# A change to a kernel

A Trainium2 kernel in raw Bass. Each change is traced through the code before it is run; then its result is given, and at the end why.

## The inputs

From the reference program:

~~~python
kernel_name = 'mk_conv_preact_d4_conv_nhwc128_r2_d8515e'
~~~

The reference program's inputs, by name, type and shape:

~~~text
x: float32 [1, 256, 256, 64]
L0_conv_Wa1: float32 [64, 16]
L0_conv_ba1: float32 [16]
L0_conv_Wa2: float32 [64, 16]
L0_conv_ba2: float32 [16]
L0_conv_Wb1: float32 [64, 16]
L0_conv_bb1: float32 [16]
L0_conv_Wb2: float32 [64, 16]
L0_conv_bb2: float32 [16]
L0_conv_ln2_g: float32 [16]
L0_conv_ln2_b: float32 [16]
L0_conv_Wg: float32 [64, 64]
L0_conv_bg: float32 [64]
L0_conv_Wz: float32 [16, 64]
L0_conv_bz: float32 [64]
L1_conv_mask: float32 [1, 256, 256]
L1_conv_pi_w: float32 [64, 64]
L1_conv_gi_w: float32 [64, 64]
L1_conv_pi_b: float32 [64]
L1_conv_gi_b: float32 [64]
L1_conv_po_w: float32 [64, 32]
L1_conv_go_w: float32 [64, 32]
L1_conv_po_b: float32 [64]
L1_conv_go_b: float32 [64]
L1_conv_ni_w: float32 [64]
L1_conv_ni_b: float32 [64]
L1_conv_no_w: float32 [32]
L1_conv_no_b: float32 [32]
L2_conv_norm_in_w: float32 [64]
L2_conv_norm_in_b: float32 [64]
L2_conv_g_in_w: float32 [128, 64]
L2_conv_p_in_w: float32 [128, 64]
L2_conv_g_out_w: float32 [64, 64]
L2_conv_norm_out_w: float32 [64]
L2_conv_norm_out_b: float32 [64]
L2_conv_p_out_w: float32 [64, 64]
L3_conv_src_mask: float32 [1, 256]
L3_conv_norm_scale: float32 [64]
L3_conv_norm_bias: float32 [64]
L3_conv_W_left: float32 [64, 64]
L3_conv_b_left: float32 [64]
L3_conv_W_right: float32 [64, 64]
L3_conv_b_right: float32 [64]
L3_conv_W_lgate: float32 [64, 64]
L3_conv_b_lgate: float32 [64]
L3_conv_W_rgate: float32 [64, 64]
L3_conv_b_rgate: float32 [64]
L3_conv_W_ogate: float32 [64, 64]
L3_conv_b_ogate: float32 [64]
L3_conv_out_norm_scale: float32 [64]
L3_conv_out_norm_bias: float32 [64]
L3_conv_W_out: float32 [64, 64]
L3_conv_b_out: float32 [64]
~~~

## The kernel

This version passes the check below. Parts that the changes do not touch are left out, as marked.

~~~python
from contextlib import ExitStack
import numpy as np
import concourse.bass as bass
from concourse import mybir
F32 = mybir.dt.float32
BF16 = mybir.dt.bfloat16
ALU = mybir.AluOpType
ACT = mybir.ActivationFunctionType
ds = bass.ds
P = 128
N = 256
C = 64
HALF = N * N // 2
T = 512
NT = HALF // T
JP = 16
SETS = {1: 4, 2: 4, 4: 2}
PITCH = HALF + 1024
# ... lines 19 to 24 left out
SEL = {1: 0, 2: JP, 4: JP + SETS[2]}
# ... lines 26 to 29 left out
    for at, n in ((K_C64, 64), (K_C32, 32), (K_C16, 16)):
# ... lines 31 to 35 left out
    for nq, at in SEL.items():
# ... lines 37 to 48 left out
def known(eng, value):
    return value if isinstance(value, int) else eng.snap(value)
def at_least(eng, sem, value):
    if not isinstance(value, int) or value > 0:
        eng.wait_ge(sem, value)
# ... lines 54 to 65 left out
WEIGHTS = RAW + ["zc"]
SLOT = {name: n for n, name in enumerate(WEIGHTS)}
SLOT["center"] = SLOT["w12"]
VECTORS = ["b12", "bg", "bz", "ln2_g", "ln2_b",
# ... lines 70 to 73 left out
VEC = {name: n for n, name in enumerate(VECTORS)}
FOLDS = [([f"wz{q}" for q in range(4)], ["bz"] * 4, "ln2_g", "ln2_b", K_C16),
# ... lines 76 to 81 left out
BIAS = {name: n for n, (name, _, _) in enumerate(FOLDED)}
# ... lines 83 to 85 left out
class Core:
    def __init__(self, nc, ctx, ins, out):
# ... lines 88 to 91 left out
        self.xT = sb("xT", [P, HALF])
        self.w = sb("w", [P, len(WEIGHTS), P])
        self.ident = sb("ident", [P, P])
# ... lines 95 to 98 left out
        self.sel = sb("sel", [P, NSEL, P], BF16)
        self.vec = sb("vec", [P, len(VECTORS)])
        self.bias = sb("bias", [P, len(FOLDED)])
# ... lines 102 to 104 left out
        self.bank = [ctx.enter_context(nc.psum_tensor(f"bank{n}", [P, T], F32)) for n in range(8)]
        self.hid_d = nc.dram_tensor("hidden_rows", (2 * P, PITCH), F32).ap()
        self.z_d = nc.dram_tensor("z_rows", (P, PITCH), F32).ap()
        self.gate_d = nc.dram_tensor("gate_rows", (P, PITCH), F32).ap()
        self.rstd_d = nc.dram_tensor("rstd_parts", (3, 2 * HALF), BF16).ap()
    def area(self, shape, at, dt=F32):
# ... lines 111 to 121 left out
    def sems(self, phase, names):
# ... lines 123 to 149 left out
        for name, raw, at in (("g2", "g_in_w", 0), ("p2", "p_in_w", 0), ("go2", "g_out_w", h * C),
                              ("pout", "p_out_w", h * C)):
            put(name, h * C, at, ins[f"L2_conv_{raw}"].T)
        for name, raw, at in (("g3", "lgate", 0), ("g3", "rgate", C), ("p3", "left", 0), ("p3", "right", C),
                              ("go3", "ogate", h * C), ("wout", "out", h * C)):
            put(name, h * C, at, ins[f"L3_conv_W_{raw}"])
    return w
def vector_layout(ins):
# ... lines 158 to 162 left out
    layer = {**dict.fromkeys(VECTORS[1:5], "L0"), **dict.fromkeys(VECTORS[5:13], "L1"),
             **dict.fromkeys(VECTORS[13:17], "L2"), **dict.fromkeys(VECTORS[17:], "L3")}
    for name, l in layer.items():
        sides = {"b_gates": ("b_lgate", "b_rgate"), "b_values": ("b_left", "b_right")}.get(name, (name,))
        raw = np.concatenate([ins[f"{l}_conv_{side}"] for side in sides])
        v[:, VEC[name]] = np.tile(raw, P // raw.shape[0])
    return v
def load_weights(core):
    nc, ins, bank = core.nc, core.ins, core.bank
    consts, at = core.area([K_ALL], 0)
    zc_t, at = core.area([P], at)
    w = lambda name: core.w[:, SLOT[name], :]
    col = lambda name: core.vec[:, VEC[name]:VEC[name] + 1]
    def columns(names, first=0, last=None):
        at = SLOT[names[0]]
        return core.w[:, at + first:at + (last or len(names)), :].rearrange("p n m -> p (n m)")
    cuts = [(n, a, min(a + 4, len(f[0]))) for n, f in enumerate(FOLDS) for a in range(0, len(f[0]), 4)]
    with ExitStack() as ctx:
        landed, placed, zc_made, bias_mm, bias_sb, turned, scaled, centred, kept = core.sems(
            "prep", "landed placed zc_made bias_mm bias_sb turned scaled centred kept")
        block = ctx.enter_context(nc.Block())
        @block.sync
        def _(sp):
            sp.dma_start(core.w[:, 0:len(RAW), :], ins["weights"]).then_inc(landed, 16)
            sp.dma_start(core.vec[:, :], ins["vectors"]).then_inc(landed, 16)
        @block.tensor
        def _(pe):
            pe.wait_ge(landed, 48)
            for n, (name, _, shift) in enumerate(FOLDED):
                rows = slice(0, C if name in STACKED else P)
                mm = pe.matmul(bank[0][:, n:n + 1], w(name)[rows, :], col(shift)[rows, :], start=True, stop=True)
# ... lines 194 to 196 left out
            for n, (f, first, last) in enumerate(cuts):
                names, centre = FOLDS[f][0], FOLDS[f][4]
# ... lines 199 to 217 left out
            dve.tensor_copy(w("zc"), bank[1][:, 0:P]).then_inc(placed, 1)
            dve.tensor_copy(core.sel[:, :, :].rearrange("p a b -> p (a b)"), consts[:, K_SEL:K_ALL]).then_inc(placed, 1)
        @block.scalar
        def _(act):
            act.dma_start(consts, ins["constants"]).then_inc(landed, 16)
            act.wait_ge(landed, 48)
            for dst, at, n in ((core.ident, K_ID, P), (core.c64, K_C64, P), (core.grp, K_GRP, P),
                               (core.summer, K_SUM, 2 * WIN), (core.cols, K_EPS5, 3)):
                nc.scalar.copy(dst[:, :], consts[:, at:at + n]).then_inc(placed, 1)
            for n, (f, first, last) in enumerate(cuts):
                act.wait_ge(centred, n + 1)
                nc.scalar.copy(columns(FOLDS[f][0], first, last), bank[2 + n % 4][:, 0:(last - first) * P]
                               ).then_inc(kept, 1)
def enter(core):
    nc, bank = core.nc, core.bank
    KC = 8
    x = core.ins["x"].rearrange("a (h p) (n k) c -> (a n) p h k c", h=2, k=KC)
    loads = N // KC
    xin, at = core.area([4, 2 * KC * C], 0)
    xpix, at = core.area([4, KC * 2 * C], at)
    xT = core.xT[:, :].rearrange("q (p k) -> q p k", k=N)
    with ExitStack() as ctx:
        paired_v, paired_a, turned, kept, counted = core.sems("enter", "paired_v paired_a turned kept counted")
        landed = core.sems("enter", "in0 in1 in2 in3")
        block = ctx.enter_context(nc.Block())
# ... lines 243 to 260 left out
        def _(sp):
            def load(i, b):
                n_at = known(sp, 4 * i + b)
                if not isinstance(i, int):
                    sem, value = pairs(i, b)
                    sp.wait_ge(sem, value - 2)
                for h in range(2):
                    sp.dma_start(xin[:, b, h * KC * C:(h + 1) * KC * C],
                                 x[ds(n_at, 1), :, h, :, :].rearrange("a p k c -> p (a k c)")
                                 ).then_inc(landed[b], 16)
            each_load(sp.Fori, load)
        @block.tensor
        def _(pe):
            def turn(i, b):
                sem, value = pairs(i, b)
                pe.wait_ge(sem, value)
                for half in range(2):
                    at_least(pe, kept, 8 * i + 2 * b + half - 7)
                    for k in range(4):
                        at = (4 * half + k) * P
                        mm = pe.transpose(bank[2 * b + half][:, k * P:(k + 1) * P], xpix[:, b, at:at + P],
                                          core.ident[:, :])
                    mm.then_inc(turned, 1)
            each_load(pe.Fori, turn)
        @block.vector
        def _(dve):
# ... lines 287 to 292 left out
            def load(i, b):
                if b % 2 == 0:
                    pair(dve, nc.vector.tensor_copy, i, b)
                if two_behind(i, b):
                    count(*two_behind(i, b))
# ... lines 298 to 301 left out
        def _(act):
            def keep(i, b):
                for half in range(2):
                    t = 8 * i + 2 * b + half
                    act.wait_ge(counted, t + 1)
                    nc.scalar.copy(xT[:, :, ds(4 * t, 4)],
                                   bank[2 * b + half][:, :].rearrange("q (k p) -> q p k", p=P)).then_inc(kept, 1)
            def load(i, b):
                if b % 2:
                    pair(act, nc.scalar.copy, i, b)
                if two_behind(i, b):
                    keep(*two_behind(i, b))
# ... lines 314 to 317 left out
    nc, bank = core.nc, core.bank
# ... lines 319 to 324 left out
        block = ctx.enter_context(nc.Block())
# ... lines 326 to 353 left out
        def _(pool):
            pool.wait_ge(dve_s, 5)
            pool.tensor_tensor(r, gvar, core.cols[:, 2:3], ALU.pow).then_inc(pow_s, 1)
        @block.tensor
        def _(pe):
            pe.wait_ge(dve_s, 1)
            pe.matmul(bank[0][:, 0:1], core.grp[:, :], mean_var[:, 0:1], start=True, stop=True).then_inc(pe_s, 1)
            pe.wait_ge(dve_s, 4)
            pe.matmul(bank[1][:, 0:1], core.grp[:, :], spread, start=True, stop=True).then_inc(pe_s, 1)
            pe.wait_ge(dve_s, 6)
            if layer == 0:
                pe.matmul(bank[2][:, 0:1], w("w12"), b, start=True, stop=True).then_inc(pe_s, 1)
                pe.matmul(bank[3][:, 0:1], w("wg"), b, start=True, stop=True).then_inc(pe_s, 1)
            else:
                pe.matmul(bank[2][:, 0:1], core.c64[:, :], b, start=True, stop=True).then_inc(pe_s, 1)
    return b12, bg, ub, gmean
def project0(core, b12):
    nc, bank, xT = core.nc, core.bank, core.xT
    first, at = core.area([4, T], 0)
    prod, at = core.area([4, T], at)
    hid, at = core.area([4, T], at)
    wst = core.w[:, SLOT["w12"], :]
    dst = core.hid_d[0:64, 0:HALF].rearrange("q (n s t) -> n q s t", s=8, t=T)
# ... lines 377 to 382 left out
    with ExitStack() as ctx:
        mm, one, two, act_s = core.sems("proj0", "mm one two act")
        stored = core.sems("proj0", "st0 st1 st2 st3")
        block = ctx.enter_context(nc.Block())
        @block.tensor
        def _(pe):
            def pair(p, b):
                for k in range(2):
                    t = 2 * p + k
                    at_least(pe, two, t - 3)
                    pe.matmul(bank[2 * (b % 2) + k][:, :], wst, xT[:, ds(t * T, T)], start=True,
                              stop=True).then_inc(mm, 1)
            each_pair(pe.Fori, pair)
        @block.scalar
        def _(act):
            def factors(p, b):
                for k in range(2):
                    t, f = 2 * p + k, 2 * (b % 2) + k
                    act.wait_ge(mm, t + 1)
                    at_least(act, two, t - 3)
                    nc.scalar.activation(first[0:64, f, :], bank[f][0:64, :], ACT.Identity,
                                         bias=b12[0:64, :]).then_inc(one, 1)
            def sigmoid(p, b):
                act.wait_ge(two, 2 * p + 2)
                at_least(act, stored[b], 8 * (p - b))
                nc.scalar.activation(hid[:, b, :], prod[:, b, :], ACT.Sigmoid).then_inc(act_s, 1)
            def pair(p, b):
                factors(p, b)
                if not (isinstance(p, int) and p == 0):
                    sigmoid(p - 1, (b - 1) % 4)
            each_pair(act.Fori, pair)
            sigmoid(NT // 2 - 1, 3)
        @block.vector
        def _(dve):
            def pair(p, b):
                for k in range(2):
                    f = 2 * (b % 2) + k
                    dve.wait_ge(one, 2 * p + k + 1)
                    at_least(dve, act_s, p - 3)
                    dve.scalar_tensor_tensor(out=prod[64 * k:64 * k + 64, b, :], in0=bank[f][64:128, :],
                                             scalar=b12[64:128, :], in1=first[0:64, f, :], op0=ALU.add,
                                             op1=ALU.mult).then_inc(two, 1)
            each_pair(dve.Fori, pair)
        @block.sync
        def _(sp):
            with sp.Fori(0, NT // 8) as i:
                for b in range(4):
                    i_at = known(sp, i)
                    sp.wait_ge(act_s, 4 * i + b + 1)
                    for k in range(2):
                        sp.dma_start(dst[ds(i_at, 1), :, 2 * b + k, :].rearrange("a q t -> q (a t)"),
                                     hid[64 * k:64 * k + 64, b, :]).then_inc(stored[b], 16)
            for s in stored:
                sp.wait_ge(s, 32 * (NT // 8))
def project(core, layer, gate_w, value_w, ogate_w, ub, gmean):
    nc, bank, xT = core.nc, core.bank, core.xT
    stacked = ogate_w is not None
    NV = 2 if stacked else 1
    NG = 3 if stacked else 1
    STEP = 2 * NG
    H = 8
    LEAD = 3
    U, STAT = [bank[0], bank[1], bank[4], bank[5]], [bank[2], bank[6]]
    FAC = [bank[3], bank[2]]
    GB = [bank[4], bank[5], bank[0], bank[1]] if stacked else [bank[4], bank[5]]
    VB = bank[6:8] if stacked else [bank[6], bank[7], bank[0], bank[1]]
    h, at = core.area([H, T], 0)
    sq = h
    sd, at = core.area([T], at)
    rec, at = core.area([T], at)
    rest, at = core.area([T], at)
    three, at = core.area([3, T], at, BF16)
    parts, at = core.area([2, NT // JP, T], at, BF16)
    res, at = core.area([4, NG * T], at)
    groups = NT // JP
    eps = core.cols[:, 1:2] if layer == 3 else core.cols[:, 0:1]
    w = lambda name: core.w[:, SLOT[name], :]
# ... lines 460 to 466 stand in the diff
        with loop(1, groups - 1) as g:
            for j in range(0, JP, 2):
                body(g, j)
        for j in range(0, JP, 2):
            body(groups - 1, j)
    def exists(t):
        return not isinstance(t, int) or t < NT
    with ExitStack() as ctx:
        (u_mm, sq_sb, sum_mm, sd_sb, rec_sb, split, fac_mm, h_sb, gate_mm, val_mm, gate_sb, val_sb, zeroed) = core.sems(
            f"proj{layer}", "u_mm sq_sb sum_mm sd_sb rec_sb split fac_mm h_sb gate_mm val_mm gate_sb val_sb zeroed")
        parts_in = core.sems(f"proj{layer}", "parts0 parts1")
        stored = core.sems(f"proj{layer}", "st0 st1 st2 st3")
        block = ctx.enter_context(nc.Block())
        @block.tensor
        def _(pe):
            def two_tiles(outs, weights, movings, made):
                for out, x, first, second in ((outs[0], movings[0], lower, upper), (outs[1], movings[1], upper, lower)):
                    pe.matmul(out[first, :], weights[lower, lower], x[lower, :], start=True, stop=True)
                    pe.matmul(out[second, :], weights[upper, upper], x[upper, :], start=True,
                              stop=True).then_inc(made, 1)
            def centered(s):
                for k in range(2):
                    at_least(pe, sq_sb, 4 * (s - 1) + 2 * k + 2)
                    columns = [(JP * (2 * k + n) + s) * T for n in range(2)]
                    two_tiles(U[2 * k:2 * k + 2], w("center"), [xT[:, at:at + T] for at in columns], u_mm)
            def mean_squares(s):
                pe.wait_ge(sq_sb, 4 * s + 4)
                for q in range(4):
                    window = WIN * (q % 2) + 2 * (JP - 1 - s)
                    mm = pe.matmul(STAT[s // 8][32 * q:32 * q + 32, :], core.summer[:, window:window + 32],
                                   sq[:, 4 * (s % 2) + q, :], start=(s % 8 == 0), stop=(s % 8 == 7))
                mm.then_inc(sum_mm, 1)
            def factor(t, g, j):
                if t in (0, JP // 2):
                    pe.wait_ge(parts_in[t // (JP // 2)], 16 * 12)
# ... lines 502 to 504 left out
                pe.matmul(FAC[j % 2][:, :], core.sel[:, SEL[1] + j, :],
                          parts[:, j // (JP // 2), g, :], start=True, stop=True).then_inc(fac_mm, 1)
            def ahead(g, j):
                t = g * JP + j
                if t < NT:
                    factor(t, t // JP, t % JP)
            def both_halves(outs, name, j, made):
                for out, r in zip(outs, (lower, upper)):
                    pe.matmul(out[:, :], w(name)[r, :], h[r, j % H, :], start=True, stop=True).then_inc(made, 1)
            def gate_banks(n):
                return [GB[n % 4], GB[(n + 1) % 4]]
            def pair(g, j):
                t = g * JP + j
                first = t == 0
                for n in range(2):
                    ahead(g, j + LEAD + n)
                if first:
                    pe.wait_ge(sq_sb, NT)
# ... lines 523 to 559 left out
        def _(act):
# ... lines 561 to 565 left out
            def root(x):
                act.wait_ge(sum_mm, 8 * (x + 1))
                at_least(act, rec_sb, x)
                nc.scalar.activation(sd, STAT[x][:, :], ACT.Sqrt, bias=eps).then_inc(sd_sb, 1)
            def pair(g, j):
                t = g * JP + j
                before = lambda n: 16 * stores[n] * (JP // 4 * g + j // 4)
                def sigmoid(n, name, tile, column):
                    act.wait_ge(gate_mm, NG * t + n + 1)
                    nc.scalar.activation(result(tile, column), GB[(NG * j + n) % len(GB)][:, :], ACT.Sigmoid,
                                         bias=bias(name)).then_inc(gate_sb, 1)
# ... lines 577 to 596 left out
        def _(pool):
            a, b, c = (three[:, n, :] for n in range(3))
            for x in range(2):
                pool.wait_ge(rec_sb, x + 1)
                if x:
                    pool.wait_ge(parts_in[0], 16 * 12)
# ... lines 603 to 610 left out
        def _(dve):
# ... lines 612 to 615 left out
            def normed(t, j):
                dve.wait_ge(fac_mm, t + 1)
                if isinstance(t, int) and t < LEAD:
                    dve.wait_ge(sum_mm, JP - 1)
                if isinstance(t, int) and t == LEAD:
                    dve.wait_ge(sum_mm, JP)
                dve.scalar_tensor_tensor(out=h[:, j % H, :], in0=xT[:, ds(t * T, T)], scalar=gmean,
                                         in1=FAC[j % 2][:, :], op0=ALU.subtract, op1=ALU.mult).then_inc(h_sb, 1)
            def tile(g, j):
                t = g * JP + j
                if exists(t + LEAD):
                    normed(t + LEAD, j + LEAD)
                for m in range(NV):
                    dve.wait_ge(val_mm, NV * t + m + 1)
                    n = NG * (t - j % 2) + (4 * (j % 2) + m if stacked else j % 2)
                    dve.wait_ge(gate_sb, n + 1)
                    r = result(j, m + 1 if stacked else 0)
                    dve.scalar_tensor_tensor(out=r, in0=VB[(NV * j + m) % len(VB)][:, :], scalar=bias(value_w),
                                             in1=r, op0=ALU.add, op1=ALU.mult).then_inc(val_sb, 1)
# ... lines 635 to 637 left out
            dve.memset(parts, 0.0).then_inc(zeroed, 1)
            inverse(0)
            for t in range(LEAD):
                normed(t, t)
            inverse(1)
            pairs(dve.Fori, pair)
        @block.sync
        def _(sp):
            sp.wait_ge(zeroed, 1)
            for x in range(2):
                for n, step in enumerate((1, 3, 4)):
                    sp.wait_ge(split, 4 * x + step)
                    for q in range(4):
                        sp.dma_start(parts[32 * n + 16 * x:32 * n + 16 * x + 16, x, q, :],
                                     three[32 * q + 16 * x:32 * q + 16 * x + 16, n, :]).then_inc(parts_in[x], 16)
            with sp.Fori(0, NT // 4) as i:
                for k in range(4):
                    at = known(sp, (4 * i + k) * T)
                    def swapped(dst, src):
                        if k % 2 == 0:
                            sp.dma_start(dst[:, ds(at, T)], src).then_inc(stored[k], 16)
                            return
                        sp.dma_start(dst[lower, ds(at, T)], src[upper, :]).then_inc(stored[k], 16)
                        sp.dma_start(dst[upper, ds(at, T)], src[lower, :]).then_inc(stored[k], 16)
                    sp.wait_ge(val_sb, i * (4 * NV) + NV * (k + 1))
                    if not stacked:
                        swapped(core.hid_d[0:P, :], result(k, 0))
                        continue
# ... lines 666 to 672 stand in the diff
    nc = core.nc
    with ExitStack() as ctx:
        landed, rep, made = core.sems(f"mask{layer}", "landed rep made")
        block = ctx.enter_context(nc.Block())
        if layer == 1:
            @block.sync
            def _(sp):
                sp.dma_start(mask, core.ins["L1_conv_mask"].rearrange("a (h p) k -> p (a h) k", h=2)).then_inc(landed, 16)
            @block.tensor
            def _(pe):
                pe.wait_ge(landed, 16)
                for kk in range(2):
                    for r in range(2):
                        mm = pe.transpose(core.bank[0][:, kk * N + r * P:kk * N + r * P + P],
                                          mask[:, r, kk * P:kk * P + P], core.ident[:, :])
                mm.then_inc(rep, 1)
            @block.vector
            def _(dve):
                dve.wait_ge(rep, 1)
                dve.tensor_copy(mask_t, core.bank[0][:, :]).then_inc(made, 1)
                dve.wait_ge(made, 1)
            return
        m = core.ins["L3_conv_src_mask"]
        m2, at = core.area([P], 6000)
        m1, at = core.area([N], at)
        ones, at = core.area([P], at)
        mcol, msq = core.fold[:, 12:14], core.fold[:, 8:10]
        @block.sync
        def _(sp):
            sp.dma_start(m2[0:2, :], m.rearrange("a (h p) -> (a h) p", h=2)).then_inc(landed, 16)
            sp.dma_start(m1[0:1, :], m).then_inc(landed, 16)
        @block.tensor
        def _(pe):
            pe.wait_ge(landed, 32)
            pe.transpose(core.bank[0][:, 0:2], m2[0:2, :], core.ident[0:2, 0:2]).then_inc(rep, 1)
            pe.wait_ge(made, 1)
            pe.matmul(core.bank[1][:, 0:N], ones[0:1, :], m1[0:1, :], start=True, stop=True).then_inc(rep, 1)
        @block.vector
        def _(dve):
            dve.memset(ones[0:1, :], 1.0).then_inc(made, 1)
            dve.wait_ge(rep, 1)
            dve.tensor_copy(mcol, core.bank[0][:, 0:2]).then_inc(made, 1)
            dve.wait_ge(rep, 2)
            dve.wait_ge(made, 2)
            dve.tensor_tensor(msq, mcol, mcol, ALU.mult).then_inc(made, 1)
            for k in range(2):
                dve.tensor_scalar(mask[:, k, :], core.bank[1][:, 0:N], mcol[:, k:k + 1], None,
                                  ALU.mult).then_inc(made, 1)
def mix(core, layer, part, channels, rows, offsets, turns, z_row, cz, mask, mask_t, sums):
    nc, bank = core.nc, core.bank
    s1, s2 = sums
    shift, msq = core.fold[:, 11:12], core.fold[:, 8:10]
    at = 4 * 2 * N
    ab, at = core.area([8, 2 * N], at)
    tt, at = core.area([4, 2 * N], at)
    zs, at = core.area([2, 2 * N], at)
    sq, at = core.area([2, 2 * N], at)
    src = [r.rearrange("(h m) (p k) -> m p h k", h=2, k=N) for r in rows]
# ... lines 731 to 733 left out
    TB = [[bank[0], bank[1]], [bank[2], bank[3]]]
    ZB = [bank[4], bank[5]]
    with ExitStack() as ctx:
        (masked_a, masked_b, turn_mm, ta_sb, tb_sb, z_mm, z_sb, sq_sb, s1_sb, s2_sb, begun, shifted) = core.sems(
            f"mix{layer}{part}", "masked_a masked_b turn_mm ta_sb tb_sb z_mm z_sb sq_sb s1_sb s2_sb begun shifted")
        landed = core.sems(f"mix{layer}{part}", "in0 in1 in2 in3")
        stored = core.sems(f"mix{layer}{part}", "st0 st1")
        t_sb = (ta_sb, tb_sb)
        block = ctx.enter_context(nc.Block())
# ... lines 743 to 759 left out
        def _(sp):
            def load(c, b):
                at = [known(sp, c + offset) for offset in offsets]
                if nturn == 2:
                    at_least(sp, turn_mm, 2 * (c - 3))
                else:
                    at_least(sp, z_mm, c - 3)
                for o in range(2):
                    sp.dma_start(loaded(o, b).rearrange("p (h k) -> p h k", h=2),
                                 src[o][ds(at[o], 1)].rearrange("m p h k -> p (m h) k")).then_inc(landed[b], 16)
            each_channel(sp.Fori, load)
            for s in stored:
                sp.wait_ge(s, 8 * channels)
        @block.tensor
        def _(pe):
# ... lines 775 to 781 left out
            def turn(c, b):
                for o in range(2):
                    if turns[o]:
                        ready(c, b, o)
                        at_least(pe, t_sb[o], c - 1)
                        x = loaded(o, b).rearrange("p (h k) -> p h k", h=2)
                        for kk in range(2):
                            for r in range(2):
                                mm = pe.transpose(TB[o][b % 2][:, kk * N + r * P:kk * N + r * P + P],
                                                  x[:, r, kk * P:kk * P + P], core.ident[:, :])
                        mm.then_inc(turn_mm, 1)
            def product(c, b):
# ... lines 794 to 800 left out
                for r in range(2):
                    for kk in range(2):
                        mm = pe.matmul(ZB[b % 2][:, r * N:r * N + N], a[:, kk, r * P:r * P + P], x[:, kk, :],
# ... lines 804 to 812 left out
        def _(act):
            def turned(c, b):
# ... lines 815 to 818 left out
            def out(c, b):
                act.wait_ge(z_mm, c + 1)
                at_least(act, stored[b % 2], 8 * (c - b % 2))
                at_least(act, s1_sb, c - 1)
                nc.scalar.copy(zs[:, b % 2, :], ZB[b % 2][:, :]).then_inc(z_sb, 1)
# ... lines 824 to 844 left out
        def _(dve):
# ... lines 846 to 856 left out
            def turned(c, b):
                for o in range(2):
# ... lines 859 to 862 left out
                    if masked_turn:
                        made = dve.tensor_tensor(turned_to(o, b), TB[o][b % 2][:, :], mask_t, ALU.mult)
                    else:
                        made = dve.tensor_copy(turned_to(o, b), TB[o][b % 2][:, :])
# ... lines 867 to 892 left out
def fold_sums(core, layer, cz, mask, sums):
# ... lines 894 to 896 left out
    at = 4 * 2 * N
    root, at = core.area([2 * N], at)
    var, at = core.area([2 * N], at)
    rec, at = core.area([2 * N], at)
    parts, at = core.area([3, 2 * N], at, BF16)
    eps = core.cols[:, 1:2] if layer == 3 else core.cols[:, 0:1]
    flat_mask = mask.rearrange("p h k -> p (h k)")
    with ExitStack() as ctx:
        dve_s, ready, rooted, split, stored = core.sems(f"var{layer}", "dve ready rooted split stored")
        block = ctx.enter_context(nc.Block())
# ... lines 907 to 930 left out
        def _(act):
            nc.scalar.activation(core.fold[:, 14:15], core.cols[:, 0:1], ACT.Sqrt)
            act.wait_ge(ready, 1)
            nc.scalar.activation(root, var, ACT.Sqrt, bias=eps).then_inc(rooted, 1)
        @block.sync
        def _(sp):
            for n in range(3):
                sp.wait_ge(split, n + 1)
                sp.dma_start(core.rstd_d[n:n + 1, :].rearrange("a (h p k) -> p (a h) k", h=2, k=N),
                             parts[:, n, :].rearrange("p (h k) -> p h k", h=2)).then_inc(stored, 16)
            sp.wait_ge(stored, 48)
def finish(core, layer, nq, bg):
    nc, bank, xT = core.nc, core.bank, core.xT
    cz = C // nq
    J = SETS[nq]
# ... lines 946 to 949 left out
    FAC, GB, OB = [bank[0], bank[1]], [bank[2], bank[3]], bank[4:8]
    z, at = core.area([2, J, T], 0)
    gate, at = core.area([2, J, T] if stored_gate else [4, T], at)
    parts, at = core.area([2, T], at, BF16)
    zn, at = core.area([2, T], at)
    TERMS = 2 if stored_gate else 4
    term, at = core.area([TERMS, T], at)
    w = lambda name: core.w[:, SLOT[name], :]
    bias = lambda name: core.bias[:, BIAS[name]:BIAS[name] + 1]
    vec = lambda name: core.vec[:, VEC[name]:VEC[name] + 1]
# ... lines 960 to 979 left out
        at = j * nq + q - n
# ... lines 981 to 991 left out
    with ExitStack() as ctx:
        fac_mm, zn_sb, gate_mm, gate_sb, out_mm, term_sb, x_sb, stat_sb, cen_mm, cen_sb, zeroed = core.sems(
            f"fin{layer}", "fac_mm zn_sb gate_mm gate_sb out_mm term_sb x_sb stat_sb cen_mm cen_sb zeroed")
        landed = core.sems(f"fin{layer}", "in0 in1")
        gates_in = core.sems(f"fin{layer}", "gate0 gate1")
        block = ctx.enter_context(nc.Block())
        @block.sync
        def _(sp):
            def load(g, e):
# ... lines 1001 to 1003 left out
                for q in range(nq):
                    sp.dma_start(z[q * 2 * cz:(q + 1) * 2 * cz, e, :, :].rearrange("p j t -> p (j t)"),
                                 core.z_d[0:2 * cz, ds(column[q], J * T)]).then_inc(landed[e], 16)
                    if nq > 1:
                        src = core.rstd_d.rearrange("n (h s t) -> (n h) s t", h=2, t=T)
# ... lines 1009 to 1011 left out
                    for n in range(3):
                        src = core.rstd_d[n:n + 1, :].rearrange("a (h s t) -> s (a h) t", h=2, t=T)
# ... lines 1014 to 1026 left out
        def _(pe):
# ... lines 1028 to 1044 left out
            def one_set(g, e, j):
# ... lines 1046 to 1060 left out
                pe.wait_ge(zn_sb, g * J + j + 1)
# ... lines 1062 to 1075 left out
        if not stored_gate:
            @block.scalar
            def _(act):
                def one_set(g, e, j):
                    for q in range(nq):
                        t = number(g, j, q)
                        act.wait_ge(gate_mm, t + 1)
                        at_least(act, term_sb, t - 3)
                        nc.scalar.activation(gate[:, ring(j, q, 4), :], GB[q % 2][:, :], ACT.Sigmoid,
                                             bias=gate_b).then_inc(gate_sb, 1)
                each_set(act.Fori, one_set)
        if layer < 3:
            @block.gpsimd
            def _(pool):
                def one_set(g, e, j):
                    for q in range(nq):
                        x = xT[:, columns(g, j, q)]
                        pool.wait_ge(term_sb, number(g, j, q) + 1)
                        pool.tensor_tensor(x, x, term[:, ring(j, q, TERMS), :], ALU.add).then_inc(x_sb, 1)
                each_set(pool.Fori, one_set)
        @block.vector
        def _(dve):
            def statistics(g, j, q):
                t = number(g, j, q)
                dve.wait_ge(x_sb, t + 1)
                dve.bn_stats(core.stats[:, ds(t, 1), :].rearrange("p a s -> p (a s)"),
                             xT[:, columns(g, j, q)]).then_inc(stat_sb, 1)
            def normed(g, e, j):
                s = g * J + j
                if j == 0:
                    dve.wait_ge(landed[e], 8 * z_loads * (g - e) + 16 * z_loads)
                dve.wait_ge(fac_mm, s + 1)
                at_least(dve, out_mm if layer < 3 else cen_mm, nq * (s - 1))
                dve.tensor_tensor(zn[:, j % 2, :], FAC[j % 2][:, :], z[:, e, j, :], ALU.mult).then_inc(zn_sb, 1)
            def gate_of(g, e, j, q):
                if stored_gate:
                    if j == 0:
                        dve.wait_ge(gates_in[e], 8 * (g - e) + 16)
                    return gate[:, e, j, :]
                dve.wait_ge(gate_sb, number(g, j, q) + 1)
                return gate[:, ring(j, q, 4), :]
            def gated(g, e, j):
                dve.wait_ge(cen_mm, g * J + j + 1)
                at_least(dve, out_mm, g * J + j - 1)
                dve.scalar_tensor_tensor(out=term[:, j % 2, :], in0=GB[j % 2][:, :], scalar=vec("out_norm_bias"),
                                         in1=gate_of(g, e, j, 0), op0=ALU.add, op1=ALU.mult).then_inc(cen_sb, 1)
            def residual(g, j):
                x = xT[:, columns(g, j, 0)]
                dve.wait_ge(out_mm, g * J + j + 1)
                dve.scalar_tensor_tensor(out=x, in0=OB[j % 4][:, :], scalar=out_b, in1=x, op0=ALU.add,
                                         op1=ALU.add).then_inc(x_sb, 1)
            def one_set(g, e, j):
                ahead = later(g, e, j, 1)
                if ahead:
                    normed(*ahead)
                if layer == 3:
                    gated(g, e, j)
                    before = earlier(g, j, 0, 2)
                    if before:
                        residual(before[0], before[1])
                    return
                for q in range(nq):
                    t = number(g, j, q)
                    gt = gate_of(g, e, j, q)
                    dve.wait_ge(out_mm, t + 1)
                    at_least(dve, x_sb, t - TERMS + 1)
                    dve.scalar_tensor_tensor(out=term[:, ring(j, q, TERMS), :], in0=OB[ring(j, q, 4)][:, :],
                                             scalar=out_b, in1=gt, op0=ALU.add, op1=ALU.mult).then_inc(term_sb, 1)
                    before = earlier(g, j, q, 2)
                    if before:
                        statistics(*before)
            dve.memset(parts, 0.0).then_inc(zeroed, 1)
            normed(0, 0, 0)
            each_set(dve.Fori, one_set)
            for n in (2, 1):
                g, j, q = earlier(groups, 0, 0, n)
                if layer == 3:
# ... lines 1153 to 1211 stand in the diff
        sums = [core.area([2 * N], n * 2 * N)[0] for n in range(2)]
        mask, at = core.area([2, N], 2 * 2 * N)
        mask_t, _ = core.area([2 * N], at)
        rows = lambda first, n: core.hid_d[first:first + n, 0:HALF]
        load_weights(core)
        enter(core)
        b12, bg, _, _ = fold_group_norm(core, 0)
        project0(core, b12)
        mix(core, 0, 0, 16, (rows(0, 64), rows(0, 64)), (0, 16), (True, False), 0, 16, None, None, sums)
        fold_sums(core, 0, 16, mask, sums)
        finish(core, 0, 4, bg)
        _, _, ub, gmean = fold_group_norm(core, 1)
        project(core, 1, "gi", "pi", None, ub, gmean)
        make_mask(core, 1, mask, mask_t)
        mix(core, 1, 0, 16, (rows(0, P), rows(0, P)), (0, 16), (True, True), 0, 32, mask, mask_t, sums)
        mix(core, 1, 1, 16, (rows(0, P), rows(0, P)), (32, 48), (False, False), 16, 32, mask, mask_t, sums)
        fold_sums(core, 1, 32, mask, sums)
        finish(core, 1, 2, None)
        _, _, ub, gmean = fold_group_norm(core, 2)
        project(core, 2, "g2", "p2", "go2", ub, gmean)
        mix(core, 2, 0, 64, (rows(0, 2 * P), rows(0, 2 * P)), (0, C), (True, True), 0, 64, None, None, sums)
        fold_sums(core, 2, 64, mask, sums)
        finish(core, 2, 1, None)
        _, _, ub, gmean = fold_group_norm(core, 3)
        project(core, 3, "g3", "p3", "go3", ub, gmean)
# ... lines 1237 to 1244 stand in the diff
    nc = bacc.Bacc("TRN2", target_bir_lowering=False, num_devices=1)
    arrays, ins = {}, {}
    inputs = {name: np.asarray(a) for name, a in inputs.items()}
    used = {name: inputs[name] for name in ("x", "L1_conv_mask", "L3_conv_src_mask")}
    for name, a in {**used, "weights": weight_layout(inputs), "vectors": vector_layout(inputs),
                    "constants": constants()}.items():
        a = np.ascontiguousarray(a)
        arrays[f"in_{name}"] = a
        ins[name] = nc.dram_tensor(f"in_{name}", a.shape, mybir.dt.from_np(a.dtype), kind="ExternalInput").ap()
    out = nc.dram_tensor("out", (1, N, N, C), F32, kind="ExternalOutput").ap()
    build(nc, ins, out)
    r = run_bass_kernel_spmd(nc, [arrays], core_ids=[0])
    return r.results[0]["out"]
~~~

## The check

Each version is built for the chip and then run in the instruction-level simulator with its race detector on. The run must end, and the outputs must be finite and agree with the reference within bounds. A version can fail by a data race, a semaphore race, a deadlock, NaN or inf, wrong values, a read of memory that it has not written, or a refusal by the build. The simulator fills memory that was never written with NaN and refuses most reads of bytes that still belong to an earlier tile.

## Change 1, to the kernel above

~~~diff
--- before.py
+++ after.py
@@ -460,7 +460,8 @@
     bias = lambda name: core.bias[:, BIAS[name]:BIAS[name] + 1]
     lower, upper = slice(0, C), slice(C, 2 * C)
     result = lambda j, m: res[:, j % 4, m * T:m * T + T]
-    stores = (NG, NG + 1)
+    swap_gate = layer == 2
+    stores = (NG, NG if layer == 3 else NG + 1)
     def pairs(loop, body):
         for j in range(0, JP, 2):
             body(0, j)
@@ -666,7 +667,10 @@
                     for m in range(2):
                         sp.dma_start(core.hid_d[m * P:m * P + P, ds(at, T)], result(k, m + 1)).then_inc(stored[k], 16)
                     sp.wait_ge(gate_sb, i * (2 * STEP) + STEP * (k // 2) + 3)
-                    swapped(core.gate_d, result(k, 0))
+                    if swap_gate:
+                        swapped(core.gate_d, result(k, 0))
+                    else:
+                        sp.dma_start(core.gate_d[:, ds(at, T)], result(k, 0)).then_inc(stored[k], 16)
             for k, s in enumerate(stored):
                 sp.wait_ge(s, 16 * stores[k % 2] * (NT // 4))
 def make_mask(core, layer, mask, mask_t):
@@ -1153,59 +1157,146 @@
                     residual(g, j)
                 else:
                     statistics(g, j, q)
-def leave(core):
-    nc, bank = core.nc, core.bank
+def finish_out(core):
+    nc, bank, xT = core.nc, core.bank, core.xT
     KC = 8
-    dst = core.out.rearrange("a (h p) (n k) c -> (a n) p h k c", h=2, k=KC)
-    stores = N // KC
-    res, at = core.area([4, 2 * KC * C], 0)
-    xT = core.xT[:, :].rearrange("q (p k) -> q p k", k=N)
-    def each_store(loop, body):
-        for b in range(4):
-            body(b, b)
-        with loop(1, stores // 4) as i:
-            for b in range(4):
-                body(4 * i + b, b)
+    PAIRS = NT // 2
+    TERMS, RES, IN = 6, 4, 3
+    FAC, GB, OB, TR = bank[0:2], bank[2:4], bank[4:6], bank[6:8]
+    z, at = core.area([IN, 2, T], 0)
+    gate, at = core.area([IN, 2, T], at)
+    parts, at = core.area([NT // JP, T], at, BF16)
+    term, at = core.area([TERMS, T], at)
+    res, at = core.area([RES, 2 * KC * C], at)
+    w = lambda name: core.w[:, SLOT[name], :]
+    vec = lambda name: core.vec[:, VEC[name]:VEC[name] + 1]
+    lower, upper = slice(0, C), slice(C, 2 * C)
+    dst = core.out.rearrange("a (h p) (n k) c -> h (a p n) (k c)", h=2, k=KC)
     with ExitStack() as ctx:
-        turned, kept_a, kept_v = core.sems("leave", "turned kept_a kept_v")
-        stored = core.sems("leave", "st0 st1 st2 st3")
-        kept = [kept_a, kept_v]
+        (fac_mm, zn_sb, cen_mm, term_sb, out_mm, y_sb, x_sb, turn_mm, kept, parts_in, zeroed) = core.sems(
+            "last", "fac_mm zn_sb cen_mm term_sb out_mm y_sb x_sb turn_mm kept parts_in zeroed")
+        landed = core.sems("last", "in0 in1 in2")
+        gates_in = core.sems("last", "gate0 gate1 gate2")
+        stored = core.sems("last", "st0 st1 st2 st3")
         block = ctx.enter_context(nc.Block())
+        @block.sync
+        def _(sp):
+            def load(u):
+                b = u % IN
+                at_least(sp, cen_mm, 2 * (u - IN) + 2)
+                sp.dma_start(z[:, b, :, :].rearrange("p j t -> p (j t)"),
+                             core.z_d[:, u * 2 * T:u * 2 * T + 2 * T]).then_inc(landed[b], 16)
+                at_least(sp, term_sb, 2 * (u - IN) + 2)
+                sp.dma_start(gate[:, b, :, :].rearrange("p j t -> p (j t)"),
+                             core.gate_d[:, u * 2 * T:u * 2 * T + 2 * T]).then_inc(gates_in[b], 16)
+            def load_parts(q):
+                for n in range(3):
+                    src = core.rstd_d[n:n + 1, :].rearrange("a (h s t) -> s (a h) t", h=2, t=T)
+                    sp.dma_start(parts[32 * n:32 * n + 32, q, :], src[JP * q:JP * q + JP, :, :]).then_inc(parts_in, 16)
+            sp.wait_ge(zeroed, 1)
+            load_parts(0)
+            for u in range(IN):
+                load(u)
+            for q in range(1, NT // JP):
+                load_parts(q)
+            for u in range(IN, PAIRS):
+                load(u)
         @block.tensor
         def _(pe):
-            for n in range(stores):
+            def two_tiles(outs, weights, movings, made):
+                for out, x, first, second in ((outs[0], movings[0], lower, upper), (outs[1], movings[1], upper, lower)):
+                    pe.matmul(out[first, :], weights[lower, lower], x[lower, :], start=True, stop=True)
+                    pe.matmul(out[second, :], weights[upper, upper], x[upper, :], start=True,
+                              stop=True).then_inc(made, 1)
+            def factors(u):
+                q, j = 2 * u // JP, 2 * u % JP
+                if j == 0:
+                    pe.wait_ge(parts_in, 16 * 3 if q == 0 else 16 * 3 * (NT // JP))
+                at_least(pe, zn_sb, 2 * u)
+                for n in range(2):
+                    pe.matmul(FAC[n][:, :], core.sel[:, SEL[1] + j + n, :], parts[:, q, :], start=True,
+                              stop=True).then_inc(fac_mm, 1)
+            def centre(u):
+                pe.wait_ge(zn_sb, 2 * u + 2)
+                at_least(pe, term_sb, 2 * u)
+                two_tiles(GB, w("zc"), [z[:, u % IN, n, :] for n in range(2)], cen_mm)
+            def out(u):
+                pe.wait_ge(term_sb, 2 * u + 2)
+                at_least(pe, y_sb, 2 * u)
+                two_tiles(OB, w("wout"), [term[:, (2 * u + n) % TERMS, :] for n in range(2)], out_mm)
+            def turn(u):
+                pe.wait_ge(x_sb, 2 * u + 2)
                 for half in range(2):
-                    at_least(pe, kept[half], n - 3)
+                    at_least(pe, kept, 2 * (u - 1) + half + 1)
                     for k in range(4):
-                        mm = pe.transpose(bank[2 * (n % 4) + half][:, k * P:(k + 1) * P],
-                                          xT[:, :, n * KC + 4 * half + k], core.ident[:, :])
-                    mm.then_inc(turned, 1)
-        def keep(half, eng, copy):
-            def one(n, b):
-                eng.wait_ge(turned, 2 * n + half + 1)
-                at_least(eng, stored[b], 8 * (n - b))
-                to = res[:, b, :].rearrange("p (h k c) -> p h k c", h=2, k=KC)
-                copy(to[:, :, 4 * half:4 * half + 4, :],
-                     bank[2 * b + half][:, :].rearrange("p (k h c) -> p h k c", k=4, h=2)).then_inc(kept[half], 1)
-            each_store(eng.Fori, one)
+                        first = u * 2 * T + 4 * half + k
+                        mm = pe.transpose(TR[half][:, k * P:(k + 1) * P], xT[:, first:(u + 1) * 2 * T:KC],
+                                          core.ident[:, :])
+                    mm.then_inc(turn_mm, 1)
+            factors(0)
+            for u in range(PAIRS + 3):
+                if u + 1 < PAIRS:
+                    factors(u + 1)
+                if u < PAIRS:
+                    centre(u)
+                if 1 <= u <= PAIRS:
+                    out(u - 1)
+                if u >= 3:
+                    turn(u - 3)
         @block.scalar
         def _(act):
-            keep(0, act, nc.scalar.copy)
+            def biased(u):
+                for t in (2 * u, 2 * u + 1):
+                    act.wait_ge(out_mm, t + 1)
+                    nc.scalar.activation(term[:, t % TERMS, :], OB[t % 2][:, :], ACT.Identity,
+                                         bias=vec("b_out")).then_inc(y_sb, 1)
+            def keep(u):
+                r = u % RES
+                at_least(act, stored[r], 32 * (u // RES))
+                to = res[:, r, :].rearrange("p (h k c) -> p h k c", h=2, k=KC)
+                for half in range(2):
+                    act.wait_ge(turn_mm, 2 * u + half + 1)
+                    nc.scalar.copy(to[:, :, 4 * half:4 * half + 4, :],
+                                   TR[half][:, :].rearrange("p (k h c) -> p h k c", k=4, h=2)).then_inc(kept, 1)
+                act.wait_ge(kept, 2 * u + 2)
+                for h in range(2):
+                    act.dma_start(dst[h, u * P:u * P + P, :], res[:, r, h * KC * C:(h + 1) * KC * C]
+                                  ).then_inc(stored[r], 16)
+            for u in range(1, PAIRS + 3):
+                if u <= PAIRS:
+                    biased(u - 1)
+                if u >= 3:
+                    keep(u - 3)
+            for r in range(RES):
+                act.wait_ge(stored[r], 32 * (PAIRS // RES))
+        @block.gpsimd
+        def _(pool):
+            for t in range(NT):
+                x = xT[:, t * T:t * T + T]
+                pool.wait_ge(y_sb, t + 1)
+                pool.tensor_tensor(x, x, term[:, t % TERMS, :], ALU.add).then_inc(x_sb, 1)
         @block.vector
         def _(dve):
-            keep(1, dve, nc.vector.tensor_copy)
-        @block.sync
-        def _(sp):
-            with sp.Fori(0, stores // 4) as i:
-                for b in range(4):
-                    at = known(sp, 4 * i + b)
-                    for s in kept:
-                        sp.wait_ge(s, 4 * i + b + 1)
-                    for h in range(2):
-                        sp.dma_start(dst[ds(at, 1), :, h, :, :].rearrange("a p k c -> p (a k c)"),
-                                     res[:, b, h * KC * C:(h + 1) * KC * C]).then_inc(stored[b], 16)
-            for s in stored:
-                sp.wait_ge(s, 8 * stores)
+            def normed(u):
+                dve.wait_ge(landed[u % IN], 16 * (u // IN) + 16)
+                for n in range(2):
+                    zt = z[:, u % IN, n, :]
+                    dve.wait_ge(fac_mm, 2 * u + n + 1)
+                    dve.tensor_tensor(zt, FAC[n][:, :], zt, ALU.mult).then_inc(zn_sb, 1)
+            def gated(u):
+                dve.wait_ge(gates_in[u % IN], 16 * (u // IN) + 16)
+                for n in range(2):
+                    t = 2 * u + n
+                    dve.wait_ge(cen_mm, t + 1)
+                    at_least(dve, x_sb, t - TERMS + 1)
+                    dve.scalar_tensor_tensor(out=term[:, t % TERMS, :], in0=GB[n][:, :], scalar=vec("out_norm_bias"),
+                                             in1=gate[:, u % IN, n, :], op0=ALU.add, op1=ALU.mult).then_inc(term_sb, 1)
+            dve.memset(parts, 0.0).then_inc(zeroed, 1)
+            normed(0)
+            for u in range(PAIRS):
+                if u + 1 < PAIRS:
+                    normed(u + 1)
+                gated(u)
 def build(nc, ins, out):
     with ExitStack() as ctx:
         core = Core(nc, ctx, ins, out)
@@ -1237,8 +1328,7 @@
         make_mask(core, 3, mask, mask_t)
         mix(core, 3, 0, 64, (rows(0, 2 * P), rows(0, 2 * P)), (0, C), (False, False), 0, 64, mask, mask_t, sums)
         fold_sums(core, 3, 64, mask, sums)
-        finish(core, 3, 1, None)
-        leave(core)
+        finish_out(core)
 def kernel(**inputs):
     import concourse.bacc as bacc
     from concourse.bass_utils import run_bass_kernel_spmd
~~~

### Trace

1. The hunks, in diff order.
   - (a) `project`: adds `swap_gate = layer == 2`; `stores` for layer 3 becomes `(NG, NG)`.
   - (b) `project` store loop: for layer 3 the gate goes to `gate_d` in one DMA, unswapped.
   - (c) `leave` becomes `finish_out`: new areas `z, gate, parts, term, res`; banks 0-1 FAC, 2-3 GB, 4-5 OB, 6-7 TR; semaphores `fac_mm … zeroed`, `landed[3]`, `gates_in[3]`, `stored[4]`, one `parts_in`; five engine bodies.
   - (d) `build`: `finish(core, 3, …)` and `leave` give way to `finish_out(core)`.

2. Hunks (a) and (b): do the store counts match? Layer 3 has NG=3. A tile sends two `hid_d` DMAs and one gate DMA, so 3 for even and odd alike: `(3, 3)`. Layer 2 keeps 3 and 4. Layer 1 is not stacked and keeps 1 and 2. The final wait `16 * stores[k % 2] * (NT // 4)` is 16·3·16 = 768, which equals the increments.

3. Unswapped gate: do the halves agree? The removed code swapped halves on odd tiles, so raw odd gates have halves exchanged. In `centre`, `two_tiles` puts x lower into `out[upper]` for the second tile, so GB[1] is exchanged too, and `term` of odd t is gate times GB in matching order. `out` runs `two_tiles` again and exchanges odd tiles back, so OB is natural when it meets `xT`. `out_norm_bias` is tiled over both halves. The orientation is consistent.

4. Space. z 3·2·512·4 = 12288 B, gate 12288, parts 4·512·2 = 4096, term 6·2048 = 12288, res 4·1024·4 = 16384; the sum is 57344 B. `project` for a stacked layer takes 16384 + 6144 + 3072 + 8192 + 24576 = 58368 B from the same origin, so this fits.

5. z ring. `load(u)` waits `cen_mm` ≥ 2(u-3)+2. For u=0,1,2 the value is ≤ 0, so there is no wait. u=3 waits 2, meaning both tiles of `centre(0)` are complete; those followed `zn_sb`, which followed `landed[0]` ≥ 16. Only one DMA per `landed[b]` is therefore in flight. u=31 uses b=1 and DVE waits 16·10+16 = 176; loads 1,4,…,31 are 11, giving 176. The gate ring likewise waits `term_sb`, with one DMA per semaphore.

6. `parts_in` is different: one semaphore serves twelve DMAs. On SP: `load_parts(0)` issues three, each `.then_inc(parts_in, 16)`. Then `for u in range(IN): load(u)` issues six DMAs with no wait, as step 5 found. Then `for q in range(1, NT // JP): load_parts(q)` issues nine more on the same `parts_in`, with no wait on the first three. PE waits `16 * 3 if q == 0`, that is 48, before `factors(0)`.

7. Can other increments meet 48? All twelve DMAs can be outstanding at once, with a possible total of 192. The Trainium skill's DMA page says a DMA's 16 counts come from engines that finish independently, that completion is not FIFO per issuing engine, and that two DMAs in flight sharing a semaphore can satisfy a wait before the earlier data has landed. It also says HWDGE engines a DMA does not use are counted immediately by the sequencer. So counts from `load_parts(1)` can fill 48 while rows of `parts[:, 0, :]` are missing.

8. Does something else hold the later loads back? The only SP waits before them are `zeroed` and the `at_least` calls with value ≤ 0. PE's other wait in `factors(0)` is `at_least(pe, zn_sb, 0)`, which emits nothing. DVE's `landed[0]` belongs to z and comes after `fac_mm` use, not before PE's read. The queue being one and the same does not order completions. Nothing closes it. The consequence would be zero rows from the memset, or a read racing the DMA write. The later wait of 16·3·4 = 192 is the full total and is sound.

9. Is that pattern found elsewhere in printed code? `project` uses `parts0` and `parts1`, each awaited at its total of 12 DMAs; `load_weights` waits 48 of 48; the layer 3 mask waits 32 of 32. The partial wait here is new.

10. Banks. FAC: `factors(u)` waits `zn_sb` 2u, so both reads of u-1 are done. GB: `centre(u)` waits `term_sb` 2u. OB: `out(u)` waits `y_sb` 2u. TR: `turn(u)` half waits `kept` 2(u-1)+half+1; u=1 waits 1 then 2. No bank is rewritten under a reader.

11. Term ring of six. ACT overwrites `term[t % 6]` after `out_mm` ≥ t+1, and each tile's increment sits on its second matmul; MATMULs complete in order, so both reads are done. Pool reads after `y_sb`. DVE rewrites at t after `x_sb` ≥ t-5, so t=6 waits 1. Closed.

12. Deadlock. u=0: `factors(1)` needs `zn_sb` 2 from `normed(0)`, then `centre(0)`. DVE runs `normed(1)`, then `gated(0)`. u=1: `centre(1)` needs `term_sb` 2; then `out(0)`. u=3: `out(2)`, then `turn(0)` with `x_sb` 2, reached through `biased(0)`. ACT at u=3 runs `biased(2)` and `keep(0)`, which PE has already supplied or is about to. Last trip u=34: `turn(31)` and `keep(31)`. No cycle.

13. Output. `xT[:, first:(u+1)*1024:8]` has 128 columns, four p rows by 32 n, matching rows u·128 of `dst`. `keep` waits `stored[r]` 32·(u//4), and the end waits 32·8 = 256, all totals. ACT waits `kept` 2u+2 before its DMA reads `res`. `vec("b_out")` and the sel layout rest on lines left out.

14. Weighing. Rings, banks, counts and orientation hold. The one unclosed place is the wait of 48 on `parts_in`, which increments of nine later, unordered DMAs can meet; the overlap is present on SP's stream from the outset. The forecast is a semaphore race reported there, before any value is compared.

Verdict before the run: it fails with a semaphore race (chance of passing: 17 in 100).

### Result

The version failed with a semaphore race.

~~~text
SemaphoreRace: SP (I-15387) increments semaphore 209:last_parts_in from 48 to 64 and is not ordered after PE (I-15515)'s wait for it >= 48, which can be met by SP (I-15378) (incremented it to 16), SP (I-15379) (incremented it to 32), SP (I-15380) (incremented it to 48) and also by SP (I-15379) (incremented it to 32), SP (I-15380) (incremented it to 48) and this update: on hardware the wait may pass after either.
~~~

## Trying a fix

Steps 6 to 8 found it: SP I-15378 to I-15380 are group 0's three loads, and the update from 48 to 64 is group 1's first, unordered after PE I-15515's wait for 48. Group 0 needs its own semaphore, which keeps its early start.

~~~diff
--- before.py
+++ after.py
@@ -1174,6 +1174,7 @@
     dst = core.out.rearrange("a (h p) (n k) c -> h (a p n) (k c)", h=2, k=KC)
     with ExitStack() as ctx:
-        (fac_mm, zn_sb, cen_mm, term_sb, out_mm, y_sb, x_sb, turn_mm, kept, parts_in, zeroed) = core.sems(
-            "last", "fac_mm zn_sb cen_mm term_sb out_mm y_sb x_sb turn_mm kept parts_in zeroed")
+        (fac_mm, zn_sb, cen_mm, term_sb, out_mm, y_sb, x_sb, turn_mm, kept, zeroed) = core.sems(
+            "last", "fac_mm zn_sb cen_mm term_sb out_mm y_sb x_sb turn_mm kept zeroed")
+        parts_in = core.sems("last", "parts0 parts1")
         landed = core.sems("last", "in0 in1 in2")
         gates_in = core.sems("last", "gate0 gate1 gate2")
@@ -1193,5 +1194,6 @@
                 for n in range(3):
                     src = core.rstd_d[n:n + 1, :].rearrange("a (h s t) -> s (a h) t", h=2, t=T)
-                    sp.dma_start(parts[32 * n:32 * n + 32, q, :], src[JP * q:JP * q + JP, :, :]).then_inc(parts_in, 16)
+                    sp.dma_start(parts[32 * n:32 * n + 32, q, :], src[JP * q:JP * q + JP, :, :]
+                                 ).then_inc(parts_in[min(q, 1)], 16)
             sp.wait_ge(zeroed, 1)
             load_parts(0)
@@ -1212,5 +1214,5 @@
                 q, j = 2 * u // JP, 2 * u % JP
                 if j == 0:
-                    pe.wait_ge(parts_in, 16 * 3 if q == 0 else 16 * 3 * (NT // JP))
+                    pe.wait_ge(parts_in[min(q, 1)], 16 * 3 if q == 0 else 16 * 3 * (NT // JP - 1))
                 at_least(pe, zn_sb, 2 * u)
                 for n in range(2):
~~~

`parts_in[0]` receives three increments of 16 and is awaited at 48; `parts_in[1]` receives nine and is awaited at 144. Both are full totals, so no outside increment can meet either wait. SP issues all twelve loads before any load that depends on PE, so no new deadlock appears. The phase uses one more semaphore, 22 instead of 21. The remaining risk is a fault in the rings or output values that the first stop hid. Chance of passing: 88 in 100.

The patched version passed the check.

The run confirms that awaiting group 0 at its full 48 and groups 1 to 3 at their full 144 ends the race, in the simulator; the patched version was not run on a chip. The patch cures the fault, keeps group 0's early start and gives up none of the change. Calling its own semaphore what group 0 "needs" is too strong: waiting for all 192 first would also close the race, at the cost of that early start.

## Why change 1 failed

The deciding rule is in the Trainium skill's DMA page: a DMA's engines finish independently, completion is not in issue order per issuing engine, and DMAs in flight that share a semaphore can fill a wait early. A chip could therefore read memset zeros or partly landed rows, though no chip run shows it. Before the change, layer 3 went through `finish`; the waits that likely guarded its `parts` loads rest on left-out lines.

The trace in hindsight. Steps 6 and 7 decided it and hold: twelve DMAs on one semaphore, a wait of 48, and nine later DMAs that can contribute to it.

Step 8 is false where it says `landed[0]` "comes after `fac_mm` use": `normed` runs `dve.wait_ge(landed[u % IN], ...)` before `dve.wait_ge(fac_mm, ...)`. Its conclusion stands, since `factors(0)` on PE waits on neither.

The other recounted numbers hold: 768, 57344, 58368, 176, 192 and 256. The patched version, which changes only `parts_in` and its waits, supports the ring, bank, orientation and deadlock checks of steps 3, 5 and 10 to 13 within the simulator. Step 13 partly rested on left-out lines for `b_out` and the sel layout.

To carry over. When a change splits a DMA load into groups awaited separately, check each wait that is below the total of its semaphore: every increment that it does not count must be ordered after the wait, or after the increments that it does count. Where one is ordered after neither, give each group its own semaphore, wait for the full count, or let the issuing engine wait for the earlier group before it issues the later one.
